# A change to a kernel

A Trainium2 kernel in raw Bass. Each change is traced through the code before it is run; then its result is given, and at the end why.

## The inputs

From the reference program:

~~~python
kernel_name = 'mk_decoder_postln_d1_seqx_r8_2929b8'
~~~

The reference program's inputs, by name, type and shape:

~~~text
x: float32 [2, 256, 128]
ctx_512: float32 [2, 512, 64]
L0_attn_Wq: float32 [128, 128]
L0_attn_bq: float32 [128]
L0_attn_Wk: float32 [8, 128]
L0_attn_Wv: float32 [8, 128]
L0_attn_bv: float32 [8]
L0_attn_Wo: float32 [128, 128]
L0_attn_bo: float32 [128]
L0_xattn_Wk: float32 [128, 128]
L0_xattn_bk: float32 [128]
L0_xattn_Wq: float32 [128, 128]
L0_xattn_bq: float32 [128]
L0_xattn_Wv: float32 [128, 128]
L0_xattn_bv: float32 [128]
L0_xattn_Wck: float32 [64, 128]
L0_xattn_bck: float32 [128]
L0_xattn_Wcq: float32 [128, 128]
L0_xattn_bcq: float32 [128]
L0_xattn_Wcv: float32 [64, 128]
L0_xattn_bcv: float32 [128]
L0_xattn_Wp: float32 [128, 128]
L0_xattn_bp: float32 [128]
L0_ffn_Wg: float32 [8, 128]
L0_ffn_W1: float32 [8, 512, 128]
L0_ffn_b1: float32 [8, 512]
L0_ffn_Wo: float32 [128, 256]
L0_ffn_bo: float32 [128]
~~~

## The kernel

This version passes the check below. Parts that the changes do not touch are left out, as marked.

~~~python
from contextlib import ExitStack
import numpy as np
import concourse.bass as bass
from concourse import mybir
F32 = mybir.dt.float32
BF16 = mybir.dt.bfloat16
U32 = mybir.dt.uint32
ALU = mybir.AluOpType
ACT = mybir.ActivationFunctionType
AX = mybir.AxisListType
P = 128
B, T, C, H, D = 2, 256, 128, 16, 8
TC, CC = 512, 64
E, HF = 8, 256
N = B * T
QT = T // P
SCALE = float(D) ** -0.5
EPS_LN = 1e-5
EPS_TOP = 1e-9
NEG = -1.0e30
HALF = 64
MROW = 48
VD = D + 1
VW = 32
TERMS = ((0, 0), (0, 1), (1, 0), (1, 1), (2, 0), (0, 2))
TERM_RUNS = (((0, 0, 2, 1), (0, 5, 1, 1), (1, 2, 2, 1), (2, 4, 1, 1)),
             ((0, 0, 3, 2), (1, 1, 2, 2), (2, 5, 1, 1)))
PAIRS = H // 2
EVICT = {"kA": "act", "qA": "act", "qB": "act", "kB": "dve", "qC": "act", "kC": "act"}
NPT = 8
CROSS_ORDER = ("BC", "CB")
NROW = 4
FIRST_W1 = 4
COSTS = {"SA": (0.43, 0.62), "SB": (0.25, 0.5), "SC": (0.22, 0.62), "MS": (0.0, 0.95), "MT": (0.15, 0.33),
# ... lines 35 to 37 left out
SHIFT = 3.4
PARTS = {"qB": 2.0, "kB": 3.0, "qC": 4.4}
LEAD = 21.96
URGENCY = {"S": (1.12, 0.8), "U": (1.05, 0.61), "PV self": 0.6, "PV cross": 0.72, "RS": 1.5, "RS kC": -0.5, "PA": 0.5, "KC": 0.9, "F": 0.09, "VC": -0.5, "GT": -3.34, "OUT": -3.34}
FIRST_SELF = 1.0
FIRST_EXPERTS = 0.5
def plan():
    groups = [(p, b, g) for b in range(B) for p in "A" for g in range(2)]
    groups += [(p, b, g) for b in range(B) for p in CROSS_ORDER[b] for g in range(2)]
    scores, shifts, probs, values = [], [], [], []
    for p, b, g in groups:
        tiles = range(QT) if p == "C" else (None,)
        scores += [("S", p, b, g, h, qt) for h in range(8) for qt in tiles] + [("MS", p, b, g)]
# ... lines 51 to 105 left out
    done, free_at, used = {}, {"pe": 0.0, "dve": 0.0, "act": 0.0}, {"w": [0.0, 0.0], "t": [0.0, 0.0], "m": [0.0], "y": [0.0]}
# ... lines 107 to 127 left out
    def urgency(s, t):
        if s[0] in ("U", "PV") and s[1:3] == ("A", 0):
            return FIRST_SELF
        if s[0] in ("S", "MS"):
            return URGENCY["S"][0 if free_at["dve"] - t < 0.8 else 1]
        if s[0] == "U":
            return URGENCY["U"][0 if free_at["act"] - t < 0.6 else 1]
        if s[0] == "RS":
            return URGENCY["RS kC" if s[1] == "kC" else "RS"]
        if s[0] == "PV":
            return URGENCY["PV self" if s[1] == "A" else "PV cross"]
        return URGENCY.get(s[0], 1.0) + (FIRST_EXPERTS if s[:2] == ("F", 0) else 0.0)
# ... lines 140 to 167 left out
        done[s] = last_of[n] = end
        out.append(s)
    return out
def build(nc, packs, out):
# ... lines 172 to 181 left out
    with ExitStack() as stack:
        def sb(name, shape, dt=F32):
            return stack.enter_context(nc.sbuf_tensor(name, shape, dt))
        def ps(name, shape):
            return stack.enter_context(nc.psum_tensor(name, shape, F32))
        def sem(name):
            return stack.enter_context(nc.semaphore(name))
        ident = sb("ident", [P, P])
        ident_bf = sb("ident_bf", [P, P], BF16)
        ident_32 = sb("ident_32", [P, 32], BF16)
        sel = sb("sel", [P, 2, 2, 3, P], BF16)
        row_ones = sb("row_ones", [P, 3])
        tri_q, tri_k = sb("tri_q", [P, P], BF16), sb("tri_k", [P, P], BF16)
        at_q, at_k = sb("at_q", [P, 2, P], BF16), sb("at_k", [P, 2, P], BF16)
# ... lines 196 to 215 left out
        q_stack = {p: sb(f"q_stack_{p}", [P, PAIRS, N], BF16) for p in "ABC"}
        k_stack_a = sb("k_stack_a", [P, N], BF16)
        k_stack_b = sb("k_stack_b", [P, PAIRS, N], BF16)
        k_stack_c = sb("k_stack_c", [P, PAIRS, B * TC], BF16)
# ... lines 220 to 222 left out
        parts_of = {k: sb(f"part_{k}", [P, 3, N], BF16) for k in ("qA", "kA", "qB", "kB", "qC")}
        left = {k: sb(f"left_{k}", [P, N]) for k in "qk"}
        part_c = sb("part_c", [P, 3, B * TC], BF16)
        val_c = sb("val_c", [P, B * TC])
        b1_stack = sb("b1_stack", [P, 2 * HF], BF16)
        NMB = len(mb_of)
        mneg = sb("mneg", [P, NMB, 3, 8])
        mpart = sb("mpart", [P, NMB, QT, 2, 3, 4], BF16)
        mrow = sb("mrow", [24, NROW, T], BF16)
        probs = sb("probs", [P, NPT, 1024])
        y_sb = sb("y_sb", [P, 8, 512])
# ... lines 234 to 241 left out
        x1 = sb("x1", [P, N // P, C])
        x2 = x1
        b1_sb = sb("b1_sb", [E, 2 * HF])
        b1_part = sb("b1_part", [E, 3, 2 * HF], BF16)
        warm, zero = sb("warm", [P, 1]), sb("zero", [P, 1])
        gate = sb("gate", [P, B, 11, QT, 8])
        gate_i = sb("gate_i", [P, B, QT, 8], U32)
        tanh_b = sb("tanh_b", [P, 4, HF])
# ... lines 250 to 257 left out
        ld_first, ld_second, ld_ctx, ld_rest, ld_row, ld_b1, ld_w1 = map(
            sem, ("ld_first", "ld_second", "ld_ctx", "ld_rest", "ld_row", "ld_b1", "ld_w1"))
        s_ident, s_ident_bf, s_sel, s_rows, s_mask, s_small, s_bsel = map(
            sem, ("ident_made", "ident_bf_made", "selectors_made", "row_ones_made", "masks_made", "small_made", "bias_sel_made"))
        cleared = {k: sem(f"cleared_{k}") for k in ("vA", "vB", "vC", "b1")}
        chain_pool, chain_dve = sem("chain_pool"), sem("chain_dve")
        s_bias, s_warm = sem("bias_scaled"), sem("warm_made")
        s_parts = {k: sem(f"parts_{k}") for k in (
            "qA0", "kA0", "qA1", "kA1", "qB0", "kB0", "qC0", "qB1", "kB1", "qC1", "kC", "b1")}
        s_b1 = sem("b1_stacked")
        s_mpart = sem("max_parts")
        s_shift = [sem(f"shift_{n}") for n in range(NMB)]
        s_pv = sem("pv_done")
# ... lines 271 to 276 left out
        def wait_full(eng, name):
            r, k = filled[name]
            eng.wait_ge(full[r], k + 1)
            return region[r]
        def emptied(ins, name):
            ins.then_inc(free[filled[name][0]], 1)
        def wait_emptied(eng, name):
            r, k = filled[name]
            eng.wait_ge(free[r], k + 1)
        def y_slot(part, b, g):
            return y_sb[:, {"A": 2 * b, "B": 4 - 4 * b, "C": 6 - 4 * b}[part] + g, :]
        def words(t):
            return t.bitcast(F32)
        def rows_of(head):
            return slice(HALF * (head % 2), HALF * (head % 2) + HALF)
        def stacked(s):
            _, name, b = s[:3]
            if name == "kA":
                return k_stack_a[:, b * T:(b + 1) * T]
            if name == "kC":
                g, j = s[3:]
                return k_stack_c[:, 4 * g + j:4 * g + j + 3:2, b * TC:(b + 1) * TC]
            dst = k_stack_b if name == "kB" else q_stack[name[1]]
            return dst[:, 4 * s[3]:4 * s[3] + 4, b * T:(b + 1) * T]
        def restacked(s, o):
            if s[1] == "kA":
                return o[:, 0:T]
            return o[:].rearrange("p (n q) -> p n q", n=2 if s[1] == "kC" else 4)
        def head_values(v):
            return v[:, 0:H * VD].rearrange("p (h w) -> p h w", w=VD)[:, :, 0:D]
        @block.tensor
        def _(pe):
            def take(r, name):
                if fills[r]:
                    pe.wait_ge(free[r], fills[r])
                filled[name] = (r, fills[r])
                fills[r] += 1
                return region[r]
            def give(ins, name):
                ins.then_inc(full[filled[name][0]], 1)
            turn = {"w": 0, "t": 0}
            def ring(kind, name):
                r = f"{kind}{turn[kind] % 2}"
                turn[kind] += 1
                return take(r, name)
            def select(o, cols, side, j, r, group, values):
                rows = slice(32 * group, 32 * group + 32)
                return nc.tensor.matmul(o[:, cols], sel[rows, side, j, r, :], values[rows, :], start=(r == 0), stop=(r == 2))
# ... lines 325 to 329 left out
            for s in steps:
                kind = s[0]
                if kind == "S":
                    _, part, b, g, h, qt = s
                    head = 8 * g + h
                    if h == 0 and not qt:
                        wait_emptied(pe, ("RS", "q" + part, b, g))
                        if part == "A":
                            wait_emptied(pe, ("RS", "kA", b))
# ... lines 339 to 341 left out
                        else:
                            for j in range(2):
                                wait_emptied(pe, ("RS", "kC", b, g, j))
                    o = ring("w", s)
                    half, pair = rows_of(head), head // 2
                    q, q0 = q_stack[part][half, pair, :], b * T
                    if part == "A":
                        for i in range(QT):
                            last = nc.tensor.matmul(o[:, i * T:(i + 1) * T], q[:, q0 + i * P:q0 + (i + 1) * P],
                                                    k_stack_a[half, q0:q0 + T], start=True, stop=True)
                    elif part == "B":
                        k = k_stack_b[half, pair, :]
                        nc.tensor.matmul(o[:, 0:P], q[:, q0:q0 + P], k[:, q0:q0 + P], start=True, stop=False)
                        for i in range(2):
                            nc.tensor.matmul(o[:, i * HALF:(i + 1) * HALF], at_q[half, i, :], tri_q[half, i * HALF:(i + 1) * HALF],
                                             start=False, stop=(i == 1))
                        nc.tensor.matmul(o[:, P:3 * P], q[:, q0 + P:q0 + T], k[:, q0:q0 + T], start=True, stop=False)
                        for i in range(2):
                            c0 = 2 * P + i * HALF
                            last = nc.tensor.matmul(o[:, c0:c0 + HALF], at_q[half, i, :], tri_q[half, i * HALF:(i + 1) * HALF],
                                                    start=False, stop=(i == 1))
                    else:
                        last = nc.tensor.matmul(o[:], q[:, q0 + qt * P:q0 + (qt + 1) * P],
                                                k_stack_c[half, pair, b * TC:(b + 1) * TC], start=True, stop=True)
# ... lines 366 to 426 left out
                elif kind == "U":
# ... lines 428 to 431 left out
                    if part == "A":
                        for kt in range(2):
                            for i in range(2):
                                c0 = i * 512 + kt * T
                                half = rows_of(i)
                                last = nc.tensor.matmul(o[:, c0:c0 + T], k_stack_a[half, q0 + kt * P:q0 + (kt + 1) * P],
                                                        q_stack[part][half, 4 * g + j, q0:q0 + T], start=True, stop=True)
                    elif part == "B":
                        pair = 4 * g + 2 * hh + j // 2
                        for i in range(2):
                            half = rows_of(i)
                            nc.tensor.matmul(o[:, i * 512:i * 512 + T], k_stack_b[half, pair, q0:q0 + P],
                                             q_stack[part][half, pair, q0:q0 + T], start=True, stop=False)
                        for n in range(2):
                            for i in range(2):
                                half = rows_of(i)
                                c0 = i * 512 + n * HALF
                                nc.tensor.matmul(o[:, c0:c0 + HALF], at_k[half, n, :], tri_k[half, n * HALF:(n + 1) * HALF],
                                                 start=False, stop=(n == 1))
                        for i in range(2):
                            half = rows_of(i)
                            c0 = i * 512 + T
                            nc.tensor.matmul(o[:, c0:c0 + P], k_stack_b[half, pair, q0 + P:q0 + T],
                                             q_stack[part][half, pair, q0 + P:q0 + T], start=True, stop=False)
                        for n in range(2):
                            for i in range(2):
                                half = rows_of(i)
                                c0 = i * 512 + T + n * HALF
                                last = nc.tensor.matmul(o[:, c0:c0 + HALF], at_k[half, n, :], tri_k[half, n * HALF:(n + 1) * HALF],
                                                        start=False, stop=(n == 1))
                    else:
                        pair = 4 * g + 2 * hh + j % 2
                        for n in range(2):
                            for i in range(2):
                                half = rows_of(i)
                                c0 = i * 512 + n * T
                                k0 = b * TC + (2 * (j // 2) + n) * P
                                last = nc.tensor.matmul(o[:, c0:c0 + T], k_stack_c[half, pair, k0:k0 + P],
                                                        q_stack[part][half, pair, q0:q0 + T], start=True, stop=True)
                    give(last, s)
                elif kind == "PV":
# ... lines 473 to 481 left out
                    for j in range(4):
# ... lines 483 to 489 left out
                        elif part == "B":
                            u = unit_of[("B", b, g, hh, j // 2 * 2)] % NPT
                            cols = slice(hh * T + kt * P, (hh + 1) * T)
                            c0 = (j % 2) * 512 + kt * T
                            v, p = v_b[:, 2 * b + kt, v_cols], probs[:, u, c0:c0 + T - kt * P]
                        else:
                            u = unit_of[("C", b, g, hh, kt // 2 * 2 + j // 2)] % NPT
                            cols = slice(hh * T, (hh + 1) * T)
                            c0 = (j % 2) * 512 + (kt % 2) * T
# ... lines 499 to 590 left out
        def _(dve):
            V = nc.vector
            linked = [0]
            def link(ins):
                linked[0] += 1
                ins.then_inc(chain_dve, 1)
                dve.wait_ge(chain_dve, linked[0])
            def split(name, b, o, scale):
                cols = slice(b * T, (b + 1) * T)
                dve.wait_ge(s_parts[f"{name}{b}"], 1)
                return V.scalar_tensor_tensor(out=left[name[0]][:, cols], in0=o, scalar=scale, in1=parts_of[name][:, 0, cols],
                                              op0=ALU.mult, op1=ALU.subtract)
            def split_low(name, b, bias):
                cols = slice(b * T, (b + 1) * T)
                done, rest_of = s_parts[f"{name}{b}"], left[name[0]][:, cols]
                V.tensor_scalar(parts_of[name][:, 1, cols], rest_of, bias, None, ALU.add).then_inc(done, 1)
                dve.wait_ge(done, 2)
                V.scalar_tensor_tensor(out=parts_of[name][:, 2, cols], in0=rest_of, scalar=bias, in1=parts_of[name][:, 1, cols],
                                       op0=ALU.add, op1=ALU.subtract).then_inc(done, 1)
            def variance(tiles):
                for i in tiles:
                    ins = V.bn_stats(stats[:, i, :], z[:, i, :])
                link(ins)
                for i in tiles:
                    ins = V.bn_aggr(mv[:, i, :], stats[:, i, :])
                ins.then_inc(s_var, 1)
            def norm(tiles, n, dst):
                dve.wait_ge(s_rstd, n + 1)
                for i in tiles:
                    ins = V.tensor_scalar(dst[:, i, :], z[:, i, :], mv[:, i, 0:1], rstd[:, n, i:i + 1],
                                          ALU.subtract, ALU.mult)
                return ins
# ... lines 623 to 644 left out
            def split_self(b):
                emptied(split("qA", b, wait_full(dve, ("qA", b))[:, 0:T], SCALE), ("qA", b))
                wait_emptied(dve, ("qA", b))
                split_low("qA", b, bias_col[:, 0:1])
                emptied(split("kA", b, wait_full(dve, ("kA", b))[:, 0:T], 1.0), ("kA", b))
                wait_emptied(dve, ("kA", b))
                split_low("kA", b, zero[:])
            split_self(0)
            n_norm = 0
            for s in steps:
                kind = s[0]
                if kind == "S":
# ... lines 657 to 660 left out
                    if part == "A":
                        dst, src = mneg[:, mb, 0:2, place], o[:].rearrange("p (a k) -> p a k", a=2)
# ... lines 663 to 668 left out
                elif kind == "MS":
                    mb = mb_of[s[1:4]]
                    wait_emptied(dve, last_s)
                    if s[1] == "B":
                        link(V.tensor_tensor(mneg[:, mb, 1, :], mneg[:, mb, 1, :], mneg[:, mb, 2, :], ALU.min))
                    rest_of = mneg[:, mb, 0:2, :].rearrange("p a (i n) -> p a i n", i=2)
# ... lines 675 to 687 left out
                elif kind == "RS" and EVICT[s[1]] == "dve":
                    o = restacked(s, wait_full(dve, s))
                    dve.wait_ge(s_rows, 1)
                    emptied(V.tensor_scalar(stacked(s), o, row_ones[:, 2:3] if s[1][0] == "k" else zero[:], None, ALU.add), s)
# ... lines 692 to 726 left out
                elif kind == "LN":
                    _, b, cross = s
                    norm(range(QT), n_norm, (x2 if cross else x1)[:, 2 * b:2 * b + 2, :]).then_inc(s_xn, 1)
# ... lines 730 to 816 left out
        def _(act):
            A = nc.scalar
# ... lines 819 to 821 left out
            def high(name, full_name, b, scale, bias):
                o = wait_full(act, full_name)
                A.activation(parts_of[name][:, 0, b * T:(b + 1) * T], o[:, 0:T], ACT.Identity, bias=bias,
                             scale=scale).then_inc(s_parts[f"{name}{b}"], 1)
            def high_self(b):
                high("qA", ("qA", b), b, SCALE, bias_col[:, 0:1])
                o = wait_full(act, ("kA", b))
                A.activation(parts_of["kA"][:, 0, b * T:(b + 1) * T], o[:, 0:T], ACT.Copy).then_inc(s_parts[f"kA{b}"], 1)
            high_self(0)
            for s in steps:
                kind = s[0]
                if kind == "U":
# ... lines 834 to 838 left out
                    if s[1] == "B":
                        ins = A.activation(dst.rearrange("p (i c) -> p i c", i=2)[:, :, 0:T + P],
                                           o[:].rearrange("p (i c) -> p i c", i=2)[:, :, 0:T + P], ACT.Exp)
# ... lines 842 to 844 left out
                elif kind == "PV" and s[4:] == (0 if s[1] == "A" else 1, last_kt[s[1]]):
                    part, b, g, hh = s[1:5]
                    act.wait_ge(s_pv, pv_of[s[1:5]] + 1)
                    emptied(A.activation(y_slot(part, b, g), region["y"][:], ACT.Copy), ("Y", part, b, g))
                elif kind == "PA":
# ... lines 850 to 854 left out
                elif kind == "RS" and EVICT[s[1]] == "act":
                    o = restacked(s, wait_full(act, s))
                    if s[1][0] == "k":
                        act.wait_ge(s_rows, 1)
                        emptied(A.activation(stacked(s), o, ACT.Identity, bias=row_ones[:, 2:3]), s)
                    else:
                        emptied(A.activation(stacked(s), o, ACT.Copy), s)
# ... lines 862 to 881 left out
        def _(pool):
            G = nc.gpsimd
            linked = [0]
            def link(ins):
                linked[0] += 1
                ins.then_inc(chain_pool, 1)
                pool.wait_ge(chain_pool, linked[0])
            def split(val, parts, done):
                link(G.tensor_tensor(val, val, parts[:, 0, :], ALU.subtract))
                G.tensor_copy(parts[:, 1, :], val).then_inc(done, 1)
                pool.wait_ge(done, 2)
                G.tensor_tensor(parts[:, 2, :], val, parts[:, 1, :], ALU.subtract).then_inc(done, 1)
            link(G.memset(ident[:], 0.0))
# ... lines 895 to 897 left out
            G.affine_select(out=ident_bf[:], in_=ident_bf[:], compare_op=ALU.not_equal, fill=1.0, base=0,
                            pattern=[[-1, P]], channel_multiplier=1).then_inc(s_ident_bf, 1)
            G.memset(v_a[:], 1.0).then_inc(cleared["vA"], 1)
            for t in (tri_q, tri_k, at_q, at_k):
                ins = G.memset(t[:], 0.0)
            link(ins)
            for i in range(2):
                half = slice(HALF * i, HALF * i + HALF)
                own, odd = [[-1, HALF]], [[1, HALF]]
                G.affine_select(out=tri_q[half, 0:HALF], in_=tri_q[half, 0:HALF], compare_op=ALU.is_ge, fill=NEG,
                                base=0, pattern=own, channel_multiplier=1)
                link(G.affine_select(out=tri_q[half, HALF:P], in_=tri_q[half, HALF:P], compare_op=ALU.is_ge, fill=NEG,
                                     base=0, pattern=own, channel_multiplier=1))
                G.affine_select(out=tri_q[half, HALF:P], in_=tri_q[half, HALF:P], compare_op=ALU.is_ge, fill=NEG,
                                base=HALF - 2, pattern=[[0, HALF]], channel_multiplier=-1)
                G.affine_select(out=tri_k[half, HALF:P], in_=tri_k[half, HALF:P], compare_op=ALU.is_ge, fill=NEG,
                                base=0, pattern=odd, channel_multiplier=-1)
                link(G.affine_select(out=tri_k[half, 0:HALF], in_=tri_k[half, 0:HALF], compare_op=ALU.is_ge, fill=NEG,
                                     base=0, pattern=odd, channel_multiplier=-1))
                G.affine_select(out=tri_k[half, 0:HALF], in_=tri_k[half, 0:HALF], compare_op=ALU.is_ge, fill=NEG,
                                base=-1, pattern=[[0, HALF]], channel_multiplier=1)
                for t, n, lo in ((at_q, 0, 0), (at_q, 1, HALF), (at_k, 0, 0), (at_k, 1, HALF)):
                    ins = G.affine_select(out=t[half, n, lo:lo + HALF], in_=t[half, n, lo:lo + HALF], compare_op=ALU.not_equal,
                                          fill=1.0, base=0, pattern=own, channel_multiplier=1)
                link(ins)
                G.affine_select(out=at_q[half, 1, HALF:P], in_=at_q[half, 1, HALF:P], compare_op=ALU.is_ge, fill=0.0,
                                base=HALF - 2, pattern=[[0, HALF]], channel_multiplier=-1)
                G.affine_select(out=at_q[half, 1, 0:HALF], in_=at_q[half, 1, 0:HALF], compare_op=ALU.is_ge, fill=1.0,
                                base=HALF - 2, pattern=[[0, HALF]], channel_multiplier=-1)
                G.affine_select(out=at_k[half, 0, 0:HALF], in_=at_k[half, 0, 0:HALF], compare_op=ALU.is_ge, fill=0.0,
                                base=-1, pattern=[[0, HALF]], channel_multiplier=1)
                ins = G.affine_select(out=at_k[half, 0, HALF:P], in_=at_k[half, 0, HALF:P], compare_op=ALU.is_ge, fill=1.0,
                                      base=-1, pattern=[[0, HALF]], channel_multiplier=1)
                link(ins)
            G.memset(half_neg[:], -0.5).then_inc(s_mask, 1)
            G.memset(v_c[:], 1.0).then_inc(cleared["vC"], 1)
            G.memset(v_b[:], 1.0).then_inc(cleared["vB"], 1)
            G.memset(words(b1_stack[:]), 0.0).then_inc(cleared["b1"], 1)
            for e in range(E):
# ... lines 937 to 939 left out
            split(val_c[:], part_c, s_parts["kC"])
# ... lines 941 to 946 left out
            G.tensor_copy(b1_part[:, 0, :], b1_sb[:]).then_inc(s_parts["b1"], 1)
            pool.wait_ge(s_parts["b1"], 1)
            split(b1_sb[:], b1_part, s_parts["b1"])
# ... lines 950 to 972 left out
        def _(sp):
# ... lines 974 to 978 left out
            sp.dma_start(b1_sb[:], packs["b1"]).then_inc(ld_b1, 16)
            stored = 0
            for s in steps:
                kind = s[0]
                if kind == "MT":
# ... lines 984 to 986 left out
                    for i in range(2):
                        row = HALF * i + MROW
                        sp.dma_start(q_stack[part][row:row + 3, 4 * g:4 * g + 4, b * T:(b + 1) * T],
                                     mrow[12 * i:12 * i + 12, mb % NROW, :]).then_inc(s_shift[mb], 16)
                    if mb == 3:
                        sp.wait_ge(cleared["b1"], 1)
                        for r in range(3):
                            sp.wait_ge(s_parts["b1"], r + 1)
                            sp.dma_start(b1_stack[E * r:E * r + E, :], b1_part[:, r, :]).then_inc(s_b1, 16)
# ... lines 996 to 1004 left out
def kernel(**inputs):
# ... lines 1006 to 1016 left out
    packs = {
        "first_0": [xT[:, 0], i["L0_attn_Wq"].T[:, order], _np.tile(i["L0_attn_Wk"].T, H), i["L0_attn_Wv"].T,
# ... lines 1019 to 1030 left out
    packs = {k: _np.ascontiguousarray(_np.concatenate(v, axis=-1)) for k, v in packs.items()}
    nc = _bacc.Bacc("TRN2", target_bir_lowering=False, num_devices=1)
    aps = {k: nc.dram_tensor(f"in_{k}", a.shape, _mybir.dt.from_np(a.dtype), kind="ExternalInput").ap()
           for k, a in packs.items()}
    out = nc.dram_tensor("out_0", (B, T, C), _mybir.dt.float32, kind="ExternalOutput").ap()
# ... lines 1036 to 1039 left out
~~~

## The check

Each version is built for the chip and then run in the instruction-level simulator with its race detector on. The run must end, and the outputs must be finite and agree with the reference within bounds. A version can fail by a data race, a semaphore race, a deadlock, NaN or inf, wrong values, a read of memory that it has not written, or a refusal by the build. The simulator fills memory that was never written with NaN and refuses most reads of bytes that still belong to an earlier tile.

## Change 1, to the kernel above

~~~diff
--- before.py
+++ after.py
@@ -46,8 +46,8 @@
     groups += [(p, b, g) for b in range(B) for p in CROSS_ORDER[b] for g in range(2)]
     scores, shifts, probs, values = [], [], [], []
     for p, b, g in groups:
-        tiles = range(QT) if p == "C" else (None,)
-        scores += [("S", p, b, g, h, qt) for h in range(8) for qt in tiles] + [("MS", p, b, g)]
+        tiles = (None,) if p == "B" else range(QT)
+        scores += [("S", p, b, g, h, qt) for h in range(4 if p == "A" else 8) for qt in tiles] + [("MS", p, b, g)]
         shifts += [("MT", p, b, g)]
         for hh in range(1 if p == "A" else 2):
             probs += [("U", p, b, g, hh, j) for j in range(0, 4, 2 if p == "B" else 1)]
@@ -191,8 +191,7 @@
         ident_32 = sb("ident_32", [P, 32], BF16)
         sel = sb("sel", [P, 2, 2, 3, P], BF16)
         row_ones = sb("row_ones", [P, 3])
-        tri_q, tri_k = sb("tri_q", [P, P], BF16), sb("tri_k", [P, P], BF16)
-        at_q, at_k = sb("at_q", [P, 2, P], BF16), sb("at_k", [P, 2, P], BF16)
+        mask_q, mask_k = sb("mask_q", [P, 2, P], BF16), sb("mask_k", [P, 2, P], BF16)
         expert_no = sb("expert_no", [P, E])
         half_neg = sb("half_neg", [P, QT])
         bias_sel = sb("bias_sel", [P, E, P], BF16)
@@ -213,14 +212,16 @@
         ctxT, wc = ctx_pack[:, 0:B * TC], ctx_pack[:, B * TC:].rearrange("p (n c) -> p n c", c=C)
         xT = sb("xT", [P, N])
         x1T = x2T = xT
-        q_stack = {p: sb(f"q_stack_{p}", [P, PAIRS, N], BF16) for p in "ABC"}
-        k_stack_a = sb("k_stack_a", [P, N], BF16)
+        q_pairs_a = sb("q_pairs_a", [P, PAIRS, N], BF16)
+        q_heads = {p: sb(f"q_heads_{p}", [P, B, PAIRS, 2, T], BF16) for p in "BC"}
+        k_stack_a = sb("k_stack_a", [P, B, 2, T], BF16)
         k_stack_b = sb("k_stack_b", [P, PAIRS, N], BF16)
         k_stack_c = sb("k_stack_c", [P, PAIRS, B * TC], BF16)
         v_a = sb("v_a", [P, N // P, VW])
         v_b = sb("v_b", [P, N // P, H * VD + VW - VD])
         v_c = sb("v_c", [P, B * TC // P, H * VD + VW - VD])
-        parts_of = {k: sb(f"part_{k}", [P, 3, N], BF16) for k in ("qA", "kA", "qB", "kB", "qC")}
+        part = {k: sb(f"part_{k}", [P, 3, N], BF16) for k in ("q", "k", "qC")}
+        parts_of = {"qA": part["q"], "kA": part["k"], "qB": part["q"], "kB": part["k"], "qC": part["qC"]}
         left = {k: sb(f"left_{k}", [P, N]) for k in "qk"}
         part_c = sb("part_c", [P, 3, B * TC], BF16)
         val_c = sb("val_c", [P, B * TC])
@@ -241,12 +242,14 @@
         rstd = sb("rstd", [P, 4 * B, QT])
         x1 = sb("x1", [P, N // P, C])
         x2 = x1
-        b1_sb = sb("b1_sb", [E, 2 * HF])
-        b1_part = sb("b1_part", [E, 3, 2 * HF], BF16)
+        b1_sb = x1[0:E].rearrange("e t c -> e (t c)")
+        b1_hi = sb("b1_hi", [E, 2 * HF], BF16)
+        b1_low = y_sb[0:E, 7, :].bitcast(BF16).rearrange("e (r n) -> e r n", r=2)
+        b1_part = [b1_hi[:], b1_low[:, 0, :], b1_low[:, 1, :]]
         warm, zero = sb("warm", [P, 1]), sb("zero", [P, 1])
         gate = sb("gate", [P, B, 11, QT, 8])
         gate_i = sb("gate_i", [P, B, QT, 8], U32)
-        tanh_b = sb("tanh_b", [P, 4, HF])
+        tanh_b = val_c[:].rearrange("p (n h) -> p n h", n=4)
         gated = sb("gated", [P, 2, HF])
         gsum = ctx_room[:, 0:4 * HF].rearrange("p (b t n) -> p b t n", b=B, t=QT)
         gT = [parts_of["qA"][:, 0:2, :].bitcast(F32), parts_of["kA"][:, 0:2, :].bitcast(F32)]
@@ -259,7 +262,7 @@
             sem, ("ld_first", "ld_second", "ld_ctx", "ld_rest", "ld_row", "ld_b1", "ld_w1"))
         s_ident, s_ident_bf, s_sel, s_rows, s_mask, s_small, s_bsel = map(
             sem, ("ident_made", "ident_bf_made", "selectors_made", "row_ones_made", "masks_made", "small_made", "bias_sel_made"))
-        cleared = {k: sem(f"cleared_{k}") for k in ("vA", "vB", "vC", "b1")}
+        cleared = {k: sem(f"cleared_{k}") for k in ("kA", "qB", "qC", "vA", "vB", "vC", "b1")}
         chain_pool, chain_dve = sem("chain_pool"), sem("chain_dve")
         s_bias, s_warm = sem("bias_scaled"), sem("warm_made")
         s_parts = {k: sem(f"parts_{k}") for k in (
@@ -292,12 +295,15 @@
         def stacked(s):
             _, name, b = s[:3]
             if name == "kA":
-                return k_stack_a[:, b * T:(b + 1) * T]
+                return [(rows_of(i), k_stack_a[rows_of(i), b, i, :]) for i in range(2)]
             if name == "kC":
                 g, j = s[3:]
-                return k_stack_c[:, 4 * g + j:4 * g + j + 3:2, b * TC:(b + 1) * TC]
-            dst = k_stack_b if name == "kB" else q_stack[name[1]]
-            return dst[:, 4 * s[3]:4 * s[3] + 4, b * T:(b + 1) * T]
+                return [(slice(0, P), k_stack_c[:, 4 * g + j:4 * g + j + 3:2, b * TC:(b + 1) * TC])]
+            pairs = slice(4 * s[3], 4 * s[3] + 4)
+            if name[0] == "q" and name != "qA":
+                return [(rows_of(i), q_heads[name[1]][rows_of(i), b, pairs, i, :]) for i in range(2)]
+            dst = k_stack_b if name == "kB" else q_pairs_a
+            return [(slice(0, P), dst[:, pairs, b * T:(b + 1) * T])]
         def restacked(s, o):
             if s[1] == "kA":
                 return o[:, 0:T]
@@ -335,34 +341,32 @@
                     if h == 0 and not qt:
                         wait_emptied(pe, ("RS", "q" + part, b, g))
                         if part == "A":
+                            pe.wait_ge(cleared["kA"], 1)
                             wait_emptied(pe, ("RS", "kA", b))
                         elif part == "B":
                             wait_emptied(pe, ("RS", "kB", b, g))
                             pe.wait_ge(s_mask, 1)
+                            pe.wait_ge(cleared["qB"], 1)
                         else:
+                            pe.wait_ge(cleared["qC"], 1)
                             for j in range(2):
                                 wait_emptied(pe, ("RS", "kC", b, g, j))
                     o = ring("w", s)
-                    half, pair = rows_of(head), head // 2
-                    q, q0 = q_stack[part][half, pair, :], b * T
+                    q0 = b * T
                     if part == "A":
-                        for i in range(QT):
-                            last = nc.tensor.matmul(o[:, i * T:(i + 1) * T], q[:, q0 + i * P:q0 + (i + 1) * P],
-                                                    k_stack_a[half, q0:q0 + T], start=True, stop=True)
-                    elif part == "B":
-                        k = k_stack_b[half, pair, :]
-                        nc.tensor.matmul(o[:, 0:P], q[:, q0:q0 + P], k[:, q0:q0 + P], start=True, stop=False)
-                        for i in range(2):
-                            nc.tensor.matmul(o[:, i * HALF:(i + 1) * HALF], at_q[half, i, :], tri_q[half, i * HALF:(i + 1) * HALF],
-                                             start=False, stop=(i == 1))
-                        nc.tensor.matmul(o[:, P:3 * P], q[:, q0 + P:q0 + T], k[:, q0:q0 + T], start=True, stop=False)
-                        for i in range(2):
-                            c0 = 2 * P + i * HALF
-                            last = nc.tensor.matmul(o[:, c0:c0 + HALF], at_q[half, i, :], tri_q[half, i * HALF:(i + 1) * HALF],
-                                                    start=False, stop=(i == 1))
+                        last = nc.tensor.matmul(o[:], q_pairs_a[:, 4 * g + h, q0 + qt * P:q0 + (qt + 1) * P],
+                                                k_stack_a[:, b, :, :].rearrange("p i k -> p (i k)"), start=True, stop=True)
                     else:
-                        last = nc.tensor.matmul(o[:], q[:, q0 + qt * P:q0 + (qt + 1) * P],
-                                                k_stack_c[half, pair, b * TC:(b + 1) * TC], start=True, stop=True)
+                        q, pair = q_heads[part][:, b, head // 2, head % 2, :], head // 2
+                    if part == "B":
+                        k = k_stack_b[:, pair, q0:q0 + T]
+                        nc.tensor.matmul(o[:, 0:T], q[:, P:T], k, start=True, stop=False)
+                        nc.tensor.matmul(o[:, T:T + P], q[:, 0:P], k[:, 0:P], start=False, stop=False)
+                        last = nc.tensor.matmul(o[:, P:3 * P], ident_bf[:], mask_q[:].rearrange("p n k -> p (n k)"),
+                                                start=False, stop=True)
+                    elif part == "C":
+                        last = nc.tensor.matmul(o[:], q[:, qt * P:(qt + 1) * P],
+                                                k_stack_c[:, pair, b * TC:(b + 1) * TC], start=True, stop=True)
                     give(last, s)
                 elif kind == "PA":
                     b = s[1]
@@ -430,44 +434,29 @@
                     o = ring("t", s)
                     q0 = b * T
                     if part == "A":
-                        for kt in range(2):
-                            for i in range(2):
+                        for i in range(2):
+                            for kt in range(2):
                                 c0 = i * 512 + kt * T
-                                half = rows_of(i)
-                                last = nc.tensor.matmul(o[:, c0:c0 + T], k_stack_a[half, q0 + kt * P:q0 + (kt + 1) * P],
-                                                        q_stack[part][half, 4 * g + j, q0:q0 + T], start=True, stop=True)
+                                last = nc.tensor.matmul(o[:, c0:c0 + T], k_stack_a[:, b, i, kt * P:(kt + 1) * P],
+                                                        q_pairs_a[:, 4 * g + j, q0:q0 + T], start=True, stop=True)
                     elif part == "B":
                         pair = 4 * g + 2 * hh + j // 2
-                        for i in range(2):
-                            half = rows_of(i)
-                            nc.tensor.matmul(o[:, i * 512:i * 512 + T], k_stack_b[half, pair, q0:q0 + P],
-                                             q_stack[part][half, pair, q0:q0 + T], start=True, stop=False)
-                        for n in range(2):
-                            for i in range(2):
-                                half = rows_of(i)
-                                c0 = i * 512 + n * HALF
-                                nc.tensor.matmul(o[:, c0:c0 + HALF], at_k[half, n, :], tri_k[half, n * HALF:(n + 1) * HALF],
-                                                 start=False, stop=(n == 1))
-                        for i in range(2):
-                            half = rows_of(i)
-                            c0 = i * 512 + T
-                            nc.tensor.matmul(o[:, c0:c0 + P], k_stack_b[half, pair, q0 + P:q0 + T],
-                                             q_stack[part][half, pair, q0 + P:q0 + T], start=True, stop=False)
-                        for n in range(2):
-                            for i in range(2):
-                                half = rows_of(i)
-                                c0 = i * 512 + T + n * HALF
-                                last = nc.tensor.matmul(o[:, c0:c0 + HALF], at_k[half, n, :], tri_k[half, n * HALF:(n + 1) * HALF],
-                                                        start=False, stop=(n == 1))
+                        near = o[:, 0:512].rearrange("p (i q) -> p i q", i=2)
+                        q = q_heads[part][:, b, pair, :, :]
+                        nc.tensor.matmul(o[:, 0:512], k_stack_b[:, pair, q0:q0 + P], q.rearrange("p i q -> p (i q)"),
+                                         start=True, stop=False)
+                        nc.tensor.matmul(o[:, 512:512 + T].rearrange("p (i q) -> p i q", i=2),
+                                         k_stack_b[:, pair, q0 + P:q0 + T], q[:, :, P:T], start=True, stop=False)
+                        nc.tensor.matmul(near[:, :, 0:P], ident_bf[:], mask_k[:], start=False, stop=True)
+                        last = nc.tensor.matmul(o[:, 512:512 + T], ident_bf[:], mask_k[:].rearrange("p n q -> p (n q)"),
+                                                start=False, stop=True)
                     else:
                         pair = 4 * g + 2 * hh + j % 2
                         for n in range(2):
-                            for i in range(2):
-                                half = rows_of(i)
-                                c0 = i * 512 + n * T
-                                k0 = b * TC + (2 * (j // 2) + n) * P
-                                last = nc.tensor.matmul(o[:, c0:c0 + T], k_stack_c[half, pair, k0:k0 + P],
-                                                        q_stack[part][half, pair, q0:q0 + T], start=True, stop=True)
+                            k0 = b * TC + (2 * (j // 2) + n) * P
+                            last = nc.tensor.matmul(o[:, n * 512:(n + 1) * 512], k_stack_c[:, pair, k0:k0 + P],
+                                                    q_heads[part][:, b, pair, :, :].rearrange("p i q -> p (i q)"),
+                                                    start=True, stop=True)
                     give(last, s)
                 elif kind == "PV":
                     _, part, b, g, hh, kt = s
@@ -490,12 +479,12 @@
                         elif part == "B":
                             u = unit_of[("B", b, g, hh, j // 2 * 2)] % NPT
                             cols = slice(hh * T + kt * P, (hh + 1) * T)
-                            c0 = (j % 2) * 512 + kt * T
+                            c0 = 512 * kt + (j % 2) * (T - kt * P)
                             v, p = v_b[:, 2 * b + kt, v_cols], probs[:, u, c0:c0 + T - kt * P]
                         else:
                             u = unit_of[("C", b, g, hh, kt // 2 * 2 + j // 2)] % NPT
                             cols = slice(hh * T, (hh + 1) * T)
-                            c0 = (j % 2) * 512 + (kt % 2) * T
+                            c0 = (kt % 2) * 512 + (j % 2) * T
                             v, p = v_c[:, 4 * b + kt, v_cols], probs[:, u, c0:c0 + T]
                         last = nc.tensor.matmul(y_open[32 * j:32 * j + VW, cols], v, p, start=(kt == 0),
                                                 stop=(kt == last_kt[part]), tile_position=(0, 32 * j))
@@ -659,7 +648,7 @@
                     place = 4 * (h % 2) + h // 2
                     o = wait_full(dve, s)
                     if part == "A":
-                        dst, src = mneg[:, mb, 0:2, place], o[:].rearrange("p (a k) -> p a k", a=2)
+                        dst, src = mneg[:, mb, qt, h:h + 5:4], o[:].rearrange("p (i k) -> p i k", i=2)
                     elif part == "B":
                         dst, src = mneg[:, mb, :, place], o[:, 0:3 * P].rearrange("p (a k) -> p a k", a=3)
                     else:
@@ -670,8 +659,8 @@
                     mb = mb_of[s[1:4]]
                     wait_emptied(dve, last_s)
                     if s[1] == "B":
-                        link(V.tensor_tensor(mneg[:, mb, 1, :], mneg[:, mb, 1, :], mneg[:, mb, 2, :], ALU.min))
-                    rest_of = mneg[:, mb, 0:2, :].rearrange("p a (i n) -> p a i n", i=2)
+                        link(V.tensor_tensor(mneg[:, mb, 1, :], mneg[:, mb, 0, :], mneg[:, mb, 1, :], ALU.min))
+                    rest_of = (mneg[:, mb, 2:0:-1, :] if s[1] == "B" else mneg[:, mb, 0:2, :]).rearrange("p a (i n) -> p a i n", i=2)
                     link(V.tensor_copy(mpart[:, mb, :, :, 0, :], rest_of))
                     link(V.tensor_tensor(rest_of, rest_of, mpart[:, mb, :, :, 0, :], ALU.subtract))
                     link(V.tensor_copy(mpart[:, mb, :, :, 1, :], rest_of))
@@ -688,7 +677,9 @@
                 elif kind == "RS" and EVICT[s[1]] == "dve":
                     o = restacked(s, wait_full(dve, s))
                     dve.wait_ge(s_rows, 1)
-                    emptied(V.tensor_scalar(stacked(s), o, row_ones[:, 2:3] if s[1][0] == "k" else zero[:], None, ALU.add), s)
+                    for rows, dst in stacked(s):
+                        ins = V.tensor_scalar(dst, o[rows], row_ones[rows, 2:3] if s[1][0] == "k" else zero[rows], None, ALU.add)
+                    emptied(ins, s)
                 elif kind == "MT":
                     mb = mb_of[s[1:4]]
                     if mb >= NROW:
@@ -726,6 +717,8 @@
                     variance(range(QT))
                 elif kind == "LN":
                     _, b, cross = s
+                    if not cross:
+                        dve.wait_ge(s_parts["b1"], 3)
                     norm(range(QT), n_norm, (x2 if cross else x1)[:, 2 * b:2 * b + 2, :]).then_inc(s_xn, 1)
                     n_norm += 1
                 elif kind == "XT":
@@ -837,14 +830,15 @@
                     o = wait_full(act, s)
                     dst = probs[:, n % NPT, :]
                     if s[1] == "B":
-                        ins = A.activation(dst.rearrange("p (i c) -> p i c", i=2)[:, :, 0:T + P],
-                                           o[:].rearrange("p (i c) -> p i c", i=2)[:, :, 0:T + P], ACT.Exp)
+                        ins = A.activation(dst[:, 0:3 * T], o[:, 0:3 * T], ACT.Exp)
                     else:
                         ins = A.activation(dst, o[:], ACT.Exp)
                     emptied(ins, s)
                 elif kind == "PV" and s[4:] == (0 if s[1] == "A" else 1, last_kt[s[1]]):
                     part, b, g, hh = s[1:5]
                     act.wait_ge(s_pv, pv_of[s[1:5]] + 1)
+                    if (part, b, g) == ("C", 0, 1):
+                        act.wait_ge(s_b1, 48)
                     emptied(A.activation(y_slot(part, b, g), region["y"][:], ACT.Copy), ("Y", part, b, g))
                 elif kind == "PA":
                     high_self(s[1])
@@ -856,9 +850,14 @@
                     o = restacked(s, wait_full(act, s))
                     if s[1][0] == "k":
                         act.wait_ge(s_rows, 1)
-                        emptied(A.activation(stacked(s), o, ACT.Identity, bias=row_ones[:, 2:3]), s)
-                    else:
-                        emptied(A.activation(stacked(s), o, ACT.Copy), s)
+                    if s[1] in ("kA", "qB", "qC"):
+                        act.wait_ge(cleared[s[1]], 1)
+                    for rows, dst in stacked(s):
+                        if s[1][0] == "k":
+                            ins = A.activation(dst, o[rows], ACT.Identity, bias=row_ones[rows, 2:3])
+                        else:
+                            ins = A.activation(dst, o[rows], ACT.Copy)
+                    emptied(ins, s)
                 elif kind == "PROJ":
                     b = s[1]
                     high("qB", ("qB", b), b, SCALE, bias_col[:, 1:2])
@@ -887,10 +886,10 @@
                 ins.then_inc(chain_pool, 1)
                 pool.wait_ge(chain_pool, linked[0])
             def split(val, parts, done):
-                link(G.tensor_tensor(val, val, parts[:, 0, :], ALU.subtract))
-                G.tensor_copy(parts[:, 1, :], val).then_inc(done, 1)
+                link(G.tensor_tensor(val, val, parts[0], ALU.subtract))
+                G.tensor_copy(parts[1], val).then_inc(done, 1)
                 pool.wait_ge(done, 2)
-                G.tensor_tensor(parts[:, 2, :], val, parts[:, 1, :], ALU.subtract).then_inc(done, 1)
+                G.tensor_tensor(parts[2], val, parts[1], ALU.subtract).then_inc(done, 1)
             link(G.memset(ident[:], 0.0))
             G.affine_select(out=ident[:], in_=ident[:], compare_op=ALU.not_equal, fill=1.0, base=0,
                             pattern=[[-1, P]], channel_multiplier=1).then_inc(s_ident, 1)
@@ -898,38 +897,19 @@
             G.affine_select(out=ident_bf[:], in_=ident_bf[:], compare_op=ALU.not_equal, fill=1.0, base=0,
                             pattern=[[-1, P]], channel_multiplier=1).then_inc(s_ident_bf, 1)
             G.memset(v_a[:], 1.0).then_inc(cleared["vA"], 1)
-            for t in (tri_q, tri_k, at_q, at_k):
+            G.memset(words(k_stack_a[:].rearrange("p b i k -> p (b i k)")), 0.0).then_inc(cleared["kA"], 1)
+            for t in (mask_q, mask_k):
                 ins = G.memset(t[:], 0.0)
             link(ins)
-            for i in range(2):
-                half = slice(HALF * i, HALF * i + HALF)
-                own, odd = [[-1, HALF]], [[1, HALF]]
-                G.affine_select(out=tri_q[half, 0:HALF], in_=tri_q[half, 0:HALF], compare_op=ALU.is_ge, fill=NEG,
-                                base=0, pattern=own, channel_multiplier=1)
-                link(G.affine_select(out=tri_q[half, HALF:P], in_=tri_q[half, HALF:P], compare_op=ALU.is_ge, fill=NEG,
-                                     base=0, pattern=own, channel_multiplier=1))
-                G.affine_select(out=tri_q[half, HALF:P], in_=tri_q[half, HALF:P], compare_op=ALU.is_ge, fill=NEG,
-                                base=HALF - 2, pattern=[[0, HALF]], channel_multiplier=-1)
-                G.affine_select(out=tri_k[half, HALF:P], in_=tri_k[half, HALF:P], compare_op=ALU.is_ge, fill=NEG,
-                                base=0, pattern=odd, channel_multiplier=-1)
-                link(G.affine_select(out=tri_k[half, 0:HALF], in_=tri_k[half, 0:HALF], compare_op=ALU.is_ge, fill=NEG,
-                                     base=0, pattern=odd, channel_multiplier=-1))
-                G.affine_select(out=tri_k[half, 0:HALF], in_=tri_k[half, 0:HALF], compare_op=ALU.is_ge, fill=NEG,
-                                base=-1, pattern=[[0, HALF]], channel_multiplier=1)
-                for t, n, lo in ((at_q, 0, 0), (at_q, 1, HALF), (at_k, 0, 0), (at_k, 1, HALF)):
-                    ins = G.affine_select(out=t[half, n, lo:lo + HALF], in_=t[half, n, lo:lo + HALF], compare_op=ALU.not_equal,
-                                          fill=1.0, base=0, pattern=own, channel_multiplier=1)
-                link(ins)
-                G.affine_select(out=at_q[half, 1, HALF:P], in_=at_q[half, 1, HALF:P], compare_op=ALU.is_ge, fill=0.0,
-                                base=HALF - 2, pattern=[[0, HALF]], channel_multiplier=-1)
-                G.affine_select(out=at_q[half, 1, 0:HALF], in_=at_q[half, 1, 0:HALF], compare_op=ALU.is_ge, fill=1.0,
-                                base=HALF - 2, pattern=[[0, HALF]], channel_multiplier=-1)
-                G.affine_select(out=at_k[half, 0, 0:HALF], in_=at_k[half, 0, 0:HALF], compare_op=ALU.is_ge, fill=0.0,
-                                base=-1, pattern=[[0, HALF]], channel_multiplier=1)
-                ins = G.affine_select(out=at_k[half, 0, HALF:P], in_=at_k[half, 0, HALF:P], compare_op=ALU.is_ge, fill=1.0,
-                                      base=-1, pattern=[[0, HALF]], channel_multiplier=1)
-                link(ins)
+            for n in range(2):
+                G.affine_select(out=mask_q[:, n, :], in_=mask_q[:, n, :], compare_op=ALU.is_ge, fill=NEG, base=0,
+                                pattern=[[-1, P]], channel_multiplier=1)
+                G.affine_select(out=mask_k[:, n, :], in_=mask_k[:, n, :], compare_op=ALU.is_ge, fill=NEG, base=0,
+                                pattern=[[1, P]], channel_multiplier=-1)
             G.memset(half_neg[:], -0.5).then_inc(s_mask, 1)
+            pool.wait_ge(s_parts["kA0"], 3)
+            for p in "BC":
+                G.memset(words(q_heads[p][:].rearrange("p b n i q -> p (b n i q)")), 0.0).then_inc(cleared["q" + p], 1)
             G.memset(v_c[:], 1.0).then_inc(cleared["vC"], 1)
             G.memset(v_b[:], 1.0).then_inc(cleared["vB"], 1)
             G.memset(words(b1_stack[:]), 0.0).then_inc(cleared["b1"], 1)
@@ -937,16 +917,16 @@
                 ins = G.memset(expert_no[:, e:e + 1], float(e))
             ins.then_inc(s_small, 1)
             wait_emptied(pool, ("KC",))
-            split(val_c[:], part_c, s_parts["kC"])
+            split(val_c[:], [part_c[:, r, :] for r in range(3)], s_parts["kC"])
             pool.wait_ge(ld_row, 16)
             pool.wait_ge(ld_rest, 16)
             for i in range(N // P):
                 ins = G.tensor_tensor(xpb[:, i, :], x_sb[:, i, :], bias_row[:, 3, :], ALU.add)
             ins.then_inc(s_xres, 1)
             pool.wait_ge(ld_b1, 16)
-            G.tensor_copy(b1_part[:, 0, :], b1_sb[:]).then_inc(s_parts["b1"], 1)
+            G.tensor_copy(b1_part[0], b1_sb).then_inc(s_parts["b1"], 1)
             pool.wait_ge(s_parts["b1"], 1)
-            split(b1_sb[:], b1_part, s_parts["b1"])
+            split(b1_sb, b1_part, s_parts["b1"])
             link(G.memset(words(bias_sel[:].rearrange("p e n -> p (e n)")), 0.0))
             for r in range(3):
                 ins = G.affine_select(out=bias_sel[0:3 * E], in_=bias_sel[0:3 * E], compare_op=ALU.not_equal, fill=1.0,
@@ -976,7 +956,7 @@
             sp.dma_start(ctx_pack, packs["ctx"]).then_inc(ld_ctx, 16)
             sp.dma_start(bias_row[:].rearrange("p n c -> p (n c)"), packs["rows"].partition_broadcast(P)).then_inc(ld_row, 16)
             sp.dma_start(rest[:], packs["rest"]).then_inc(ld_rest, 16)
-            sp.dma_start(b1_sb[:], packs["b1"]).then_inc(ld_b1, 16)
+            sp.dma_start(b1_sb, packs["b1"]).then_inc(ld_b1, 16)
             stored = 0
             for s in steps:
                 kind = s[0]
@@ -986,13 +966,17 @@
                     wait_emptied(sp, s)
                     for i in range(2):
                         row = HALF * i + MROW
-                        sp.dma_start(q_stack[part][row:row + 3, 4 * g:4 * g + 4, b * T:(b + 1) * T],
-                                     mrow[12 * i:12 * i + 12, mb % NROW, :]).then_inc(s_shift[mb], 16)
+                        pairs = slice(4 * g, 4 * g + 4)
+                        if part == "A":
+                            dst = q_pairs_a[row:row + 3, pairs, b * T:(b + 1) * T]
+                        else:
+                            dst = q_heads[part][row:row + 3, b, pairs, i, :]
+                        sp.dma_start(dst, mrow[12 * i:12 * i + 12, mb % NROW, :]).then_inc(s_shift[mb], 16)
                     if mb == 3:
                         sp.wait_ge(cleared["b1"], 1)
                         for r in range(3):
                             sp.wait_ge(s_parts["b1"], r + 1)
-                            sp.dma_start(b1_stack[E * r:E * r + E, :], b1_part[:, r, :]).then_inc(s_b1, 16)
+                            sp.dma_start(b1_stack[E * r:E * r + E, :], b1_part[r]).then_inc(s_b1, 16)
                     if 0 <= mb - FIRST_W1 < E // 2:
                         for e in (2 * (mb - FIRST_W1), 2 * (mb - FIRST_W1) + 1):
                             sp.dma_start(w1T[:, e, :], packs["w1T"][:, e * 2 * HF:(e + 1) * 2 * HF]).then_inc(ld_w1, 16)
~~~

### Trace

1. The diff, in order.
 - Plan: part A gets S steps for `h` in 0..3 and `qt` in 0..1.
 - Masks: `mask_q`/`mask_k` [P,2,P] replace tri/at.
 - Stacks: `q_pairs_a`, `q_heads[B,C]` and `k_stack_a` [P,B,2,T]; `part["q"]`/`part["k"]` are shared by A and B.
 - Aliases: `b1_sb` in `x1`, `b1_low` in `y_sb` slot 7, `tanh_b` in `val_c`.
 - Semaphores: `cleared` gains kA, qB, qC; new waits on PE, ACT, DVE (`s_parts["b1"]`), ACT (`s_b1`) and Pool (`s_parts["kA0"]`).
 - PE: S and U use 128-row contraction with new column layouts; PV offsets follow.
 - DVE: maximum destinations, a reversed slice in MS, RS as a loop.
 - ACT: exp of 768 columns, RS as a loop.
 - Pool: memsets, masks, `split` with a list. SP: shift DMA destinations.

2. Part A S. For `h`=0..3 the stationary is `q_pairs_a[:, 4*g+h, ...]`, 128 queries, and the moving operand is `k_stack_a[:, b]` as 2×256 columns, exactly one bank. Columns i*256+k hold head 2*(4g+h)+i, since the other half of `k_stack_a[:, b, i]` is zero. The maximum goes to `mneg[:, mb, qt, h:h+5:4]`: `h`=0 gives 0,4; `h`=3 gives 3,7. The old place 4*(head%2)+head//2 is the same number, 4*i+pair. `h == 0 and not qt` is true at `qt`=0, so the waits run once. The `plan` lines that state what MS needs are left out.

3. Are the zeros there before use? `G.memset(words(k_stack_a...))` covers 2*2*256 bf16 = 512 words and raises `cleared["kA"]`. ACT waits for it before its two half writes, and PE waits for it and for the RS emptied count. `q_heads` is 2*8*2*256 = 8192 bf16 = 4096 words; ACT waits `cleared["qB"]`/`["qC"]` before writing, PE before S. `emptied(ins, s)` rides on the second ACT write; the Trainium skill's PSUM page calls the ScalarE queue strict FIFO, so the first half is not left behind. No unwritten byte is met: `q_pairs_a` and `k_stack_b`/`c` get all 128 rows from `slice(0, P)`.

4. Part B S in PSUM. Matmul one starts on columns 0:256 and clears the bank's bits. Matmul two, `start=False` on 256:384, finds clear bits and overwrites. Matmul three adds the masks on 128:384, where all bits are set. The PSUM page's accumulation rule gives exactly that. Contents: 0:128 = q1·k0, 128:256 = q1·k1 diagonal, 256:384 = q0·k0 diagonal. Both diagonals receive a triangle; `mask_q` keeps p−k ≥ 0 and fills -1e30, finite. The sum is right.

5. MS for B. Does the row order still match? Index 1 becomes the min of 0 and 1 (query tile 1), index 2 is tile 0. `2:0:-1` picks 2 then 1, so tile 0 comes first. The `rearrange` splits only the last dimension. A negative element step is a form the hardware steps allow; whether the builder's slicing takes it is not printed. A residual risk stays on this line.

6. Part B U. Bank 0: i*256+q from key tile 0, both heads at once. Bank 1: 512+i*128+q for key tile 1, queries 128..255, shapes [P,2,128] on both sides. Masks go to `near[:, :, 0:P]` and 512:768, bits set in both. `mask_k` keeps q−p ≥ 0, correct for keys on partitions. Exp covers 0:768, all written. PV: `kt`=0 gives c0 = (j%2)*256, width 256; `kt`=1 gives 512+(j%2)*128, width 128. They agree.

7. Part C U and PV. Column n*512+i*256+q; PV reads (kt%2)*512+(j%2)*256, from unit kt//2*2+j//2, which is pair j//2 and key half kt//2. Part A keeps i*512+kt*256, its old layout. Agreed for first and last `kt`.

8. Masks and order on Pool. The second mask memset carries the link, then four `affine_select`s touch four different regions. The removed last link sat before `half_neg`; does `s_mask` still cover the selects? Per the GPSIMD page each core takes instructions in order and completion needs all eight cores, so the `half_neg` completion follows all four. `ident_bf` is older in the same queue and is covered too. U has no mask wait, but the group's S on PE came first.

9. `pool.wait_ge(s_parts["kA0"], 3)`. ACT adds 1, `split_low` adds 2, from `split_self(0)` ahead of DVE's step loop. Everything PE's A scores take from Pool by the printed lines (`kA`) precedes this wait; the identities, `vA` and the mask do too. No cycle appears; `start` is unseen.

10. Shared `part["q"]`. Does `high("qB", b)` overwrite qA parts in use? It writes only the columns of batch b, after PE fills ("qB", b). The name `x1T = xT` and the LN/XT steps indicate PROJ of b follows LN of b, hence all A restacks of b; PE order then places the RS reads first. `needs` is left out. `gT[0]` lies over all of `part["q"]`, where qB of b=1 sits until its restack; GT steps are late, with urgency -3.34, and follow the experts of b=0. The exact order is in omitted plan lines, so this is a possible fault only.

11. `b1_sb` in `x1[0:8]`, 4*128 = 512 = 2*HF. Pool reads it at the copy, the subtract, the second copy and the last subtract; the increments reach 3 at the end. DVE waits 3 before the self LN write. Could that wait hang? Pool reaches it after KC, `xpb`, `ld_b1`; SP issues `ld_b1` before its loop. The residual `xpb`, made just before b1 on Pool and signalled by `s_xres`, lies behind the same KC wait, so the b1 wait adds little. It closes on printed lines, given KC's place in the plan.

12. `b1_low` is slot 7. `y_slot("C",0,1)` = 6+1 = 7; all other parts give 0..6. ACT waits `s_b1` ≥ 48 = 3*16 first, and SP issues those DMAs at `mb == 3`. The bitcast gives 1024 bf16 = 2*512.

13. `tanh_b` needs 4*256 = 1024 = `val_c`. Experts follow the cross LN, which follows RS kC, which needs the Pool split. Ordered by dataflow.

14. Shift DMA: [3,4,256] against 12 rows of 256, rows 48..50 and 112..114 of head half i, group pairs only. S of the group is emptied before MT, so neither RS nor S is still in flight.

15. Space: q stacks +16384, `k_stack_a` +1024, parts −6144, b1 −4096, tanh −4096, masks −512: +2560 bytes per partition. The total cannot be formed.

16. Weighing. No certain fault shows. The riskiest new access is the reuse of slot 7, closed by `act.wait_ge(s_b1, 48)`; next come the `gT[0]` overlap and the reversed slice, both resting on unprinted lines. The forecast is a pass.

Verdict before the run: it passes the check (chance of passing: 77 in 100).

### Result

The version passed the check.

## Why change 1 passed

A near version failed with a data race:

~~~text
RaceCondition: Single-core race (core 0)
WRITE(y_sb) without proper synchronization with prior op READ(y_sb) that updates b1_stacked to 32, but this WRITE only waited on b1_stacked >= 0. The prior op is SDMA packets on HWDGE queue of SP (qSPDynamicHW) engines 0,1,2,3,4,5,6,7 (#15 on engine 0).
Prior Instruction I-3186 :  SP DMACopy wait:S[parts_b1]>=2 out=[dt.bfloat16@b1_stack_set+4096:[[512, 8], [1, 512]]] in=[dt.bfloat16@y_sb_set+7168:[[8192, 8], [1, 512]]] queue=qSPDynamicHW mode=Copy oob_is_err=True cce_op=AluOpType.bypass single_packet=False ant_dge_precooked=False  update:S[b1_stacked]+=16
[cut]
~~~

From that version to this one:

~~~diff
--- before.py
+++ after.py
@@ -718,4 +718,6 @@
                 elif kind == "LN":
                     _, b, cross = s
+                    if not cross:
+                        dve.wait_ge(s_parts["b1"], 3)
                     norm(range(QT), n_norm, (x2 if cross else x1)[:, 2 * b:2 * b + 2, :]).then_inc(s_xn, 1)
                     n_norm += 1
@@ -836,4 +838,6 @@
                     part, b, g, hh = s[1:5]
                     act.wait_ge(s_pv, pv_of[s[1:5]] + 1)
+                    if (part, b, g) == ("C", 0, 1):
+                        act.wait_ge(s_b1, 48)
                     emptied(A.activation(y_slot(part, b, g), region["y"][:], ACT.Copy), ("Y", part, b, g))
                 elif kind == "PA":
~~~

The riskiest place is `y_sb` slot 7. The change puts `b1_low` on its first 8 partitions, while ACT's final copy for ("C",0,1) writes the same slot (6+1 = 7); every other `y_slot` result is 0 to 6.

The near version lacks `act.wait_ge(s_b1, 48)` and DVE's `dve.wait_ge(s_parts["b1"], 3)`, and failed; the message concerns the first, and what the second guards in `x1` is not shown by it. The message names I-3186, a DMA reading `y_sb_set+7168` with row step 8192: slot 7 starts at 7·512 fp32, which is 7168 bf16 elements. The output offset 4096 = 8·512 marks it as `r` = 1. The write waited for `b1_stacked >= 0`. The message does not name the writer; the diff points to ACT's slot-7 copy, the only write to which it adds a wait for `b1_stacked`.

The rule, from the DMA skill page and the message: a DMA's full completion count shows that it is done with its bytes, and a partial count does not. Three DMAs of 16 each share `s_b1`; 48 means all three are done, whereas a lower shared count can mix increments. Pool's own accesses to `b1_low` are covered too, since SP issues the third DMA only after `sp.wait_ge(s_parts["b1"], r + 1)` reaches 3.

In the passing kernel before the change, `b1_part` was a buffer of its own, so slot 7 had no second user. The passing version is not run on a chip.

The trace in hindsight. Step 12 decided it: slot 7 has one `y_slot` user, and "ACT waits `s_b1` ≥ 48 = 3*16 first" is the line whose absence failed in the near version.

Step 10 is false in one place: "`gT[0]` lies over all of `part["q"]`". `gT[0]` takes `parts_of["qA"][:, 0:2, :]`, two of the three planes; plane 2 is outside it.

The byte changes in step 15 recount to +2560. Steps 10 and 13 rested on the left-out plan, as did step 8's claim that S precedes U, and step 11 on "given KC's place in the plan". The result settles, for this build and simulator, step 5's reversed slice, step 9's and 11's hang questions and step 10's overlap.

To carry over. When a change puts a scratch operand into a slot of a buffer that another engine later writes, find every DMA that reads the scratch and check that the writer waits for the full count of all of them, here 3·16 = 48, since the DMA of `b1_hi` shares `s_b1` with the two that read slot 7.
